# A change to a kernel

A Trainium2 kernel in raw Bass. Each change is traced through the code before it is run; then its result is given, and at the end why.

## The kernel

This version passes the check below. Parts that the changes do not touch are left out, as marked.

~~~python
from contextlib import ExitStack
import concourse.bass as bass
from concourse import mybir
F32 = mybir.dt.float32
F32R = mybir.dt.float32r
I32 = mybir.dt.int32
ALU = mybir.AluOpType
ACT = mybir.ActivationFunctionType
X = mybir.AxisListType.X
P = 128
EPS = 1e-5
MASKED = -1e30
MASKED_EXP = -3e38
class Unit:
    def __init__(self, pair, side):
        self.pair, self.side = pair, side
    def back(self, n):
        return Unit(self.pair + (self.side - n) // 2, (self.side - n) % 2)
    def times(self, n, plus=0):
        return self.pair * (2 * n) + (self.side * n + plus)
    def first(self):
        return isinstance(self.pair, int) and self.times(1) == 0
    def within(self, units):
        return not isinstance(self.pair, int) or 0 <= self.times(1) < units
# ... lines 25 to 27 left out
def build(nc, x, cond, mask, norm_scale, norm_bias, wq, bq, wk, bk, wv, bv, film_w, film_b,
          film_scale, film_bias, out_w, out_b, consts, out):
    B, T, D = x.shape
    E = cond.shape[1]
    HEAD = 16
    H = D // HEAD
    KD = D // P
# ... lines 35 to 37 left out
    UNITS = B * T // UT
    UB = UT // T
    TB = P // T
    PAIR = 2 * HEAD
    G = P // PAIR
    V0, K0, O0 = D, 2 * D, 3 * D
    ROWS = PAIR + 1
    STEPS = UNITS + 3
    LOOP = (4, UNITS - 2)
    assert KD == 2 and UB == 4 and P % T == 0 and H * HEAD == D
    x_u = x.rearrange("b t d -> (b t) d").rearrange("(u j p) d -> p u j d", j=TILES, p=P)
    out_u = out.rearrange("b t d -> (b t) d").rearrange("(u j p) d -> p u j d", j=TILES, p=P)
    with ExitStack() as ctx:
        def sb(name, shape, dt=F32):
            return ctx.enter_context(nc.sbuf_tensor(name, shape, dt))
        def sem(name):
            return ctx.enter_context(nc.semaphore(name))
        def bank(name):
            return ctx.enter_context(nc.psum_tensor(name, [P, 512], F32))
        MASK_C = TILES * PAIR
        const = sb("const", [P, P + MASK_C + P // HEAD])
        ident = const[:, 0:P]
        head_mask = const[:, P:P + MASK_C]
        head_ones = const[:, P + MASK_C:P + MASK_C + P // HEAD]
# ... lines 62 to 75 stand in the diff
        wv_full = sb("wv_full", [P, KD, D])
        o_bias = sb("o_bias", [P, D])
        b_rows = sb("b_rows", [ROWS, 2 * D], F32R)
        one_rows = sb("one_rows", [ROWS, P], F32R)
        kt_rows = sb("kt_rows", [65, D], F32R)
        tok_rows = sb("tok_rows", [65, B * T], F32R)
        MASK_P = B * T // P
        mask_raw = sb("mask_raw", [MASK_P, P], I32)
        mask_row = sb("mask_row", [MASK_P, P], F32R)
        film_raw = sb("film_raw", [P, KE, 2 * D])
        cond_s = sb("cond_s", [B, E])
        cond_t = sb("cond_t", [B, E])
# ... lines 88 to 95 stand in the diff
        def two(name, shape, dt=F32):
            return [sb(f"{name}{i}", shape, dt) for i in range(2)]
        xa = two("xa", [P, TILES, D])
        xr = two("xr", [P, TILES, D])
        bn = two("bn", [P, TILES, 6])
        mv = two("mv", [P, TILES, 2])
        var_e = two("var_e", [P, TILES])
        neg_rstd = two("neg_rstd", [P, TILES])
        rstd = two("rstd", [P, TILES])
        shift = two("shift", [P, TILES])
        z = two("z", [P, TILES, D])
        z_hi = two("z_hi", [P, KD, UT], F32R)
        z_lo = two("z_lo", [P, KD, UT], F32R)
        k_max = two("k_max", [P, KD * UB])
        k_sum = two("k_sum", [P, KD * UB])
# ... lines 111 to 123 left out
        mv2 = two("mv2", [P, TILES, 2])
        var_e2 = two("var_e2", [P, TILES])
        neg_rstd2 = two("neg_rstd2", [P, TILES])
        rstd2 = two("rstd2", [P, TILES])
        shift2 = two("shift2", [P, TILES])
        yn = two("yn", [P, TILES, D])
        h_scaled = two("h_scaled", [P, KD, UT])
        hp = two("hp", [P, KD, UT])
        th = two("th", [P, KD, UT])
        h2 = two("h2", [P, KD, UT])
        h_hi = two("h_hi", [P, KD, UT], F32R)
        h_lo = two("h_lo", [P, KD, UT], F32R)
        res = two("res", [P, TILES, D])
        ps_z, ps_k = bank("ps_z"), bank("ps_k")
        ps_qv, ps_t, ps_yo = (ctx.enter_context(nc.psum_tensor(name, [P, 2, 512], F32))
# ... lines 139 to 145 stand in the diff
        s_zeros, s_power, s_whi, s_split, s_nbw, s_brps, s_bfull, s_brdy, s_krows, s_maskrow = map(
            sem, ["s_zeros", "s_power", "s_whi", "s_split", "s_nbw", "s_brps", "s_bfull", "s_brdy",
                  "s_krows", "s_maskrow"])
        s_split_v = sem("s_split_v")
        s_maskf, s_bhi, s_ob, s_vbias, s_emb, s_embt = map(sem, ["s_maskf", "s_bhi", "s_ob", "s_vbias", "s_emb", "s_embt"])
        s_ctanh, s_csilu, s_ctps, s_ct, s_fps, s_f1, s_filmdone = map(
            sem, ["s_ctanh", "s_csilu", "s_ctps", "s_ct", "s_fps", "s_f1", "s_filmdone"])
        x_in = [sem("x_in0"), sem("x_in1")]
        r_in = [sem("r_in0"), sem("r_in1")]
        r_biased = sem("r_biased")
        stored = [sem("stored0"), sem("stored1")]
        bn_done, stats_x, var_x, rstd_x, neg_x, shift_x, z_done = map(
            sem, ["bn_done", "stats_x", "var_x", "rstd_x", "neg_x", "shift_x", "z_done"])
        zt_full, zhi_done, zlo_done = map(sem, ["zt_full", "zhi_done", "zlo_done"])
        kt_full, kmax_done, kexp_done, krec_done, ksoft_done = map(
            sem, ["kt_full", "kmax_done", "kexp_done", "krec_done", "ksoft_done"])
        qv_full, qmax_done, qsub_done, qexp_done, v_done = map(
            sem, ["qv_full", "qmax_done", "qsub_done", "qexp_done", "v_done"])
        t_full, t_read = map(sem, ["t_full", "t_read"])
        a_full, a_read, diag_act, diag_dve = map(sem, ["a_full", "a_read", "diag_act", "diag_dve"])
        y_full, qrec_done, y_read = map(sem, ["y_full", "qrec_done", "y_read"])
        bn2_done, stats_y, var_y, rstd_y, neg_y, shift_y, yn_done = map(
            sem, ["bn2_done", "stats_y", "var_y", "rstd_y", "neg_y", "shift_y", "yn_done"])
        h_full, film_mul, film_add, tanh_done, silu_done, hhi_done, hlo_done = map(
            sem, ["h_full", "film_mul", "film_add", "tanh_done", "silu_done", "hhi_done", "hlo_done"])
        o_full, res_done = map(sem, ["o_full", "res_done"])
# ... lines 172 to 176 left out
        def steps(engine, head, step, tail):
            head()
            for s in range(1, LOOP[0]):
                step(Unit(s // 2, s % 2))
            with engine.Fori(LOOP[0] // 2, LOOP[1] // 2) as pair:
                step(Unit(pair, 0))
                step(Unit(pair, 1))
            for s in range(LOOP[1], UNITS - 1):
                step(Unit(s // 2, s % 2))
            tail()
        first, second = Unit(0, 0), Unit(0, 1)
        fifth, fourth, third, penult, last_unit = [Unit((UNITS - n) // 2, (UNITS - n) % 2) for n in (5, 4, 3, 2, 1)]
        def o_of(bank):
            return bank[:].rearrange("p (j c) -> p j c", j=TILES)
        def diagonal(u, g):
            r = slice(g * PAIR, (g + 1) * PAIR)
            return (a_diag[u.side][r, :, :, :, r].rearrange("p i k j c -> p (i k j) c"),
                    a_pair[u.side][r].rearrange("p i k j c -> p (i k j) c"))
        @block.sync
        def _(sp):
            def load_x(u):
                if u.within(UNITS):
# ... lines 199 to 215 stand in the diff
            def step(s):
                load_x(s.back(-2))
                u = s.back(2)
                if u.within(UNITS):
                    wait(sp, res_done, u.times(1, -1))
                    sp.dma_start(xr[u.side][:], x_u[:, u.times(1)]).then_inc(r_in[u.side], 16)
                u = s.back(3)
                if u.within(UNITS):
                    wait(sp, res_done, u.times(1, 1))
                    sp.dma_start(out_u[:, u.times(1)], res[u.side][:]).then_inc(stored[u.side], 16)
            def tail():
                for s in range(UNITS - 1, STEPS):
                    step(Unit(s // 2, s % 2))
            steps(sp, lambda: step(first), step, tail)
            for side in range(2):
                sp.wait_ge(stored[side], 16 * UNITS // 2)
        @block.gpsimd
        def _(pool):
# ... lines 234 to 240 left out
            def scale_and_shift(u, stats, mv_t, var, var_done, scale, scale_done, negative, negative_done,
# ... lines 242 to 244 left out
                nc.gpsimd.tensor_scalar(var[u.side][:], mv_t[u.side][:, :, 1], EPS, None, ALU.add).then_inc(var_done, 1)
# ... lines 246 to 248 left out
                nc.gpsimd.tensor_scalar(negative[u.side][:], scale[u.side][:], -1.0, None,
                                        ALU.mult).then_inc(negative_done, 1)
                wait(pool, negative_done, u.times(1, 1))
                nc.gpsimd.tensor_tensor(offset[u.side][:], mv_t[u.side][:, :, 0], negative[u.side][:],
                                        ALU.mult).then_inc(offset_done, 1)
            def z_of(u):
                scale_and_shift(u, stats_x, mv, var_e, var_x, rstd, rstd_x, neg_rstd, neg_x, shift, shift_x, z_done)
                wait(pool, shift_x, u.times(1, 1))
                wait(pool, zt_full, u.times(1, -1))
                for j in range(TILES):
                    last = nc.gpsimd.tensor_scalar(z[u.side][:, j], xa[u.side][:, j], rstd[u.side][:, j:j + 1],
                                                   shift[u.side][:, j:j + 1], ALU.mult, ALU.add)
# ... lines 261 to 263 left out
            z_of(Unit(0, 0))
# ... lines 265 to 267 left out
            pool.wait_ge(s_whi, 2)
            nc.gpsimd.tensor_tensor(w_lo[:, :, V0:V0 + D], wv_full[:], w_hi[:, :, V0:V0 + D].bitcast(F32),
                                    ALU.subtract).then_inc(s_split_v, 1)
            z_of(Unit(0, 1))
# ... lines 272 to 274 left out
            def film_shift(u):
                wait(pool, film_mul, u.times(1, 1))
                wait(pool, silu_done, u.times(1, -1))
                nc.gpsimd.tensor_tensor(
                    hp[u.side][:].rearrange("p k (b t) -> p k b t", t=T),
                    h_scaled[u.side][:].rearrange("p k (b t) -> p k b t", t=T),
                    film_s[:, :, bass.ds(u.times(UB), UB), None].to_broadcast([P, KD, UB, T]),
                    ALU.add).then_inc(film_add, 1)
            def softmax_k(u):
                wait(pool, krec_done, u.times(1, 1))
                wait(pool, t_full, u.times(TILES, -TILES))
                nc.gpsimd.tensor_tensor(
                    k_soft[u.side][:].rearrange("p k (b t) -> p (k b) t", t=T),
                    k_exp[u.side][:].rearrange("p k (b t) -> p (k b) t", t=T),
                    k_rec[u.side][:, :, None].to_broadcast([P, KD * UB, T]), ALU.mult).then_inc(ksoft_done, 1)
            def silu_low(u):
                wait(pool, hhi_done, u.times(1, 1))
                wait(pool, o_full, u.times(1, -1))
                nc.gpsimd.tensor_tensor(h_lo[u.side][:], h2[u.side][:], h_hi[u.side][:].bitcast(F32),
                                        ALU.subtract).then_inc(hlo_done, 1)
            def bias_residual(u):
                if u.first():
                    pool.wait_ge(s_ob, 16)
                wait(pool, r_in[u.side], (u.pair + 1) * 16)
                nc.gpsimd.tensor_tensor(xr[u.side][:], xr[u.side][:], o_bias[:, None, :].to_broadcast([P, TILES, D]),
                                        ALU.add).then_inc(r_biased, 1)
            def step(s):
                of(s.back(2), y_scale)
                of(s.back(-2), z_of)
# ... lines 304 to 312 stand in the diff
                film_shift(third)
                bias_residual(third)
                silu_low(third)
                y_scale(penult)
                bias_residual(penult)
                y_scale(last_unit)
                silu_low(penult)
                bias_residual(last_unit)
            steps(pool, head, step, tail)
        @block.scalar
        def _(act):
            act.dma_start(const[:], consts).then_inc(s_const, 16)
            act.dma_start(w_raw[:, :, K0:K0 + D], wk.rearrange("(k p) n -> p k n", p=P)).then_inc(s_wk, 16)
            def weights_high(c):
                for k in range(KD):
                    last = nc.scalar.activation(w_hi[:, k, c:c + D], w_raw[:, k, c:c + D], ACT.Copy,
                                                scale=n_scale[:, k:k + 1])
                last.then_inc(s_whi, 1)
            def z_high(u):
                wait(act, zt_full, u.times(1, 1))
                wait(act, qv_full, u.times(TILES, -TILES))
                nc.scalar.activation(z_hi[u.side][:], ps_z[:].rearrange("p (k t) -> p k t", k=KD),
                                     ACT.Copy).then_inc(zhi_done, 1)
            act.wait_ge(s_cols, 1)
            act.wait_ge(s_wk, 16)
            weights_high(K0)
            act.wait_ge(s_maskf, 1)
# ... lines 340 to 349 stand in the diff
            def v_of(u, j):
                wait(act, qsub_done, u.times(TILES, j + 1))
                wait(act, a_full, u.times(1, -1))
                nc.scalar.activation(v[u.side][:, j], ps_qv[:, j, V0:V0 + D], ACT.Copy).then_inc(v_done, 1)
            def transposed(u):
                wait(act, y_full, u.times(1, -1))
                for j in range(TILES):
                    wait(act, t_full, u.times(TILES, j + 1))
                    nc.scalar.activation(qk_t[u.side][:, j].rearrange("p a k t -> p (a k t)"), ps_t[:, j],
                                         ACT.Copy).then_inc(t_read, 1)
            def y_normalised(u):
                wait(act, shift_y, u.times(1, 1))
                wait(act, h_full, u.times(1, -1))
                for j in range(TILES):
# ... lines 364 to 376 left out
            def diagonal_blocks(u):
                wait(act, a_read, u.times(1, 1))
                wait(act, y_full, u.times(1, -1))
                nc.scalar.activation(*diagonal(u, G - 1), ACT.Copy).then_inc(diag_act, 1)
# ... lines 381 to 387 left out
            def silu_high(u):
                wait(act, silu_done, u.times(1, 1))
                wait(act, o_full, u.times(1, -1))
                nc.scalar.activation(h_hi[u.side][:], h2[u.side][:], ACT.Copy).then_inc(hhi_done, 1)
            def step(s):
                of(s.back(1), transposed)
                of(s.back(-1), z_high)
                of(s.back(2), y_normalised)
                of(s, k_exponential)
                v_of(s, 0)
                of(s.back(1), diagonal_blocks)
                of(s.back(2), silu_tanh)
                q_exponential(s)
                v_of(s, 1)
                of(s.back(2), silu_high)
            def head():
                k_exponential(first)
# ... lines 405 to 410 stand in the diff
                v_of(first, 1)
                act.wait_ge(s_wo, 16)
                nc.scalar.activation(w_hi[:, :, O0:O0 + D], w_raw[:, :, O0:O0 + D], ACT.Copy,
                                     scale=0.5).then_inc(s_whi, 1)
            def tail():
                transposed(penult)
                k_exponential(last_unit)
                y_normalised(third)
                v_of(last_unit, 0)
                q_exponential(last_unit)
                v_of(last_unit, 1)
                diagonal_blocks(penult)
                silu_tanh(third)
                transposed(last_unit)
# ... lines 425 to 431 left out
        def _(dve):
# ... lines 433 to 443 left out
                stats(u, xa, x_in[u.side], [(u.pair + 1) * 16] * TILES, bn, bn_done)
            def x_mean(u):
                mean_variance(u, bn, bn_done, mv, shift_x, stats_x)
            def z_low(u):
                wait(dve, zhi_done, u.times(1, 1))
                nc.vector.tensor_tensor(z_lo[u.side][:], ps_z[:].rearrange("p (k t) -> p k t", k=KD),
                                        z_hi[u.side][:].bitcast(F32), ALU.subtract).then_inc(zlo_done, 1)
            def weights_low(c, at):
                dve.wait_ge(s_whi, at)
                for k in range(KD):
                    last = nc.vector.scalar_tensor_tensor(w_lo[:, k, c:c + D], w_raw[:, k, c:c + D],
                                                          n_scale[:, k:k + 1], w_hi[:, k, c:c + D].bitcast(F32),
                                                          ALU.mult, ALU.subtract)
                last.then_inc(s_split, 1)
# ... lines 458 to 465 stand in the diff
            last.then_inc(s_nbw, 1)
            dve.wait_ge(s_mask, 16)
            nc.vector.tensor_scalar(mask_row[:], mask_raw[:], 1.0, MASKED, ALU.is_equal, ALU.mult).then_inc(s_maskf, 1)
            weights_low(K0, 1)
# ... lines 470 to 476 stand in the diff
            nc.vector.tensor_tensor(b_full[:, kb], b_raw[:, kb], ps_yo[0:ROWS, 1, 0:D], ALU.add).then_inc(s_bfull, 1)
            dve.wait_ge(s_bfull, 1)
            nc.vector.tensor_copy(b_rows[:, kb], b_full[:, kb])
            nc.vector.tensor_copy(kt_rows[0:1, :], b_full[0:1, kb]).then_inc(s_bfull, 1)
# ... lines 481 to 502 stand in the diff
                wait(dve, qv_full, u.times(TILES, j + 1))
                nc.vector.tensor_reduce(q_max[u.side][:, j], q_of(j), X, ALU.max).then_inc(qmax_done, 1)
            def less_maximum(u, j):
                wait(dve, qmax_done, u.times(TILES, j + 1))
                wait(dve, qexp_done, u.times(1, -1))
                nc.vector.tensor_tensor(q_sub[u.side][:, j].rearrange("p (h c) -> p h c", c=HEAD), q_of(j),
                                        q_max[u.side][:, j, :, None].to_broadcast([P, H, HEAD]),
                                        ALU.subtract).then_inc(qsub_done, 1)
            def k_maximum(u):
                wait(dve, kt_full, u.times(1, 1))
                wait(dve, kexp_done, u.times(1, -1))
                nc.vector.tensor_reduce(k_max[u.side][:], ps_k[:].rearrange("p (n t) -> p n t", t=T), X,
                                        ALU.max, negate=True).then_inc(kmax_done, 1)
            def residual(u, bank):
                wait(dve, o_full, u.times(1, 1))
                wait(dve, r_biased, u.times(1, 1))
# ... lines 519 to 524 stand in the diff
                    h_scaled[u.side][:].rearrange("p k (b t) -> p k b t", t=T),
                    ps_t[:, :, 0:UT].rearrange("p k (b t) -> p k b t", t=T),
                    film_g[:, :, bass.ds(u.times(UB), UB), None].to_broadcast([P, KD, UB, T]),
                    ALU.mult).then_inc(film_mul, 1)
            def k_reciprocal(u):
                wait(dve, kexp_done, u.times(1, 1))
                wait(dve, ksoft_done, u.times(1, -1))
                nc.vector.reciprocal(k_rec[u.side][:], k_sum[u.side][:]).then_inc(krec_done, 1)
            def a_masked(u, bank=ps_yo):
                wait(dve, a_full, u.times(1, 1))
                wait(dve, diag_act, u.times(1, -1))
                wait(dve, diag_dve, u.times(1, -1))
                if u.first():
                    dve.wait_ge(s_vbias, 1)
                for k in range(KD):
                    last = nc.vector.scalar_tensor_tensor(
                        a_pair[u.side][:, :, k].rearrange("p i j c -> p i (j c)"),
                        bank[:, :, k * MASK_C:(k + 1) * MASK_C], v_bias[:, k:k + 1],
                        head_mask[:, None, :].to_broadcast([P, TB, MASK_C]),
                        ALU.add, ALU.mult)
# ... lines 545 to 551 left out
            def silu(u):
                wait(dve, tanh_done, u.times(1, 1))
                wait(dve, hlo_done, u.times(1, -1))
                nc.vector.scalar_tensor_tensor(h2[u.side][:].rearrange("p k t -> p (k t)"),
                                               th[u.side][:].rearrange("p k t -> p (k t)"), 1.0,
                                               hp[u.side][:].rearrange("p k t -> p (k t)"),
                                               ALU.add, ALU.mult).then_inc(silu_done, 1)
            def q_reciprocal(u):
                wait(dve, y_full, u.times(1, 1))
                nc.vector.reciprocal(q_rec[u.side][:].rearrange("p j (k h) -> p j k h", k=KD),
                                     ps_yo[:, :, 0:KD * YC].rearrange("p j (k c) -> p j k c", c=YC)[:, :, :, P:YC]
                                     ).then_inc(qrec_done, 1)
            def y_of(u):
                wait(dve, qrec_done, u.times(1, 1))
                wait(dve, yn_done, u.times(1, -1))
                for j in range(TILES):
                    nc.vector.tensor_tensor(
                        y[u.side][:, j].rearrange("p (k h c) -> p k h c", k=KD, c=HEAD),
                        ps_yo[:, j, 0:KD * YC].rearrange("p (k c) -> p k c", c=YC)[:, :, 0:P]
                        .rearrange("p k (h c) -> p k h c", c=HEAD),
                        q_rec[u.side][:, j].rearrange("p (k h) -> p k h", k=KD)[:, :, :, None]
                        .to_broadcast([P, KD, H // KD, HEAD]), ALU.mult).then_inc(y_read, 1)
                stats(u, y, y_read, [u.times(TILES, j + 1) for j in range(TILES)], bn2, bn2_done)
                mean_variance(u, bn2, bn2_done, mv2, shift_y, stats_y)
            def film_shift(u):
# ... lines 577 to 579 left out
                nc.vector.tensor_tensor(
                    hp[u.side][:].rearrange("p k (b t) -> p k b t", t=T),
                    h_scaled[u.side][:].rearrange("p k (b t) -> p k b t", t=T),
                    film_s[:, :, bass.ds(u.times(UB), UB), None].to_broadcast([P, KD, UB, T]),
                    ALU.add).then_inc(film_add, 1)
            def y_normalised(u):
                wait(dve, rstd_y, u.times(1, 1))
                wait(dve, h_full, u.times(1, -1))
                for j in range(TILES):
                    last = nc.vector.tensor_scalar(yn[u.side][:, j], y[u.side][:, j], mv2[u.side][:, j, 0:1],
                                                   rstd2[u.side][:, j:j + 1], ALU.subtract, ALU.mult)
                last.then_inc(yn_done, 1)
            def silu_low(u):
                wait(dve, hhi_done, u.times(1, 1))
                wait(dve, hlo_done, u.times(1, 0))
                wait(dve, o_full, u.times(1, -1))
                nc.vector.tensor_tensor(h_lo[u.side][:], h2[u.side][:], h_hi[u.side][:].bitcast(F32),
                                        ALU.subtract).then_inc(hlo_done, 1)
            def step(s):
# ... lines 599 to 605 stand in the diff
                if s.back(3).within(UNITS):
                    residual(s.back(3), ps_yo[:, :, 0:D])
                maximum(s, 0)
                less_maximum(s, 0)
                of(h, film_factor)
                a_masked(a)
                k_reciprocal(s)
# ... lines 613 to 625 stand in the diff
                dve.wait_ge(s_bhi, 1)
                nc.vector.tensor_tensor(b_rows[32:33, 0:D], b_full[32:33, 0:D], b_rows[32:33, 0:D].bitcast(F32),
                                        ALU.subtract).then_inc(s_brdy, 1)
                k_maximum(first)
                dve.wait_ge(s_ctanh, 1)
                nc.vector.scalar_tensor_tensor(cond_silu[:], cond_t[:], 1.0, cond_s[:], ALU.add,
                                               ALU.mult).then_inc(s_csilu, 1)
                maximum(first, 0)
                less_maximum(first, 0)
                x_stats(first.back(-2))
                x_mean(first.back(-2))
                k_reciprocal(first)
# ... lines 638 to 643 stand in the diff
                for side in range(2):
                    last = nc.vector.tensor_copy(
# ... lines 646 to 655 stand in the diff
                maximum(last_unit, 0)
                less_maximum(last_unit, 0)
                k_reciprocal(last_unit)
                maximum(last_unit, 1)
                less_maximum(last_unit, 1)
                film_factor(third)
                a_masked(penult)
                diagonal_blocks(penult, range(G - 1))
                silu(third)
                q_reciprocal(penult)
                y_of(penult)
                a_masked(last_unit, ps_qv)
                diagonal_blocks(last_unit, range(G))
                residual(third, o_of(ps_z))
                q_reciprocal(last_unit)
# ... lines 671 to 677 left out
                silu(last_unit)
                silu_low(last_unit)
                residual(penult, o_of(ps_k))
                residual(last_unit, o_of(ps_z))
            steps(dve, head, step, tail)
        @block.tensor
        def _(pe):
            def z_transposed(u):
                wait(pe, z_done, u.times(1, 1))
                wait(pe, zlo_done, u.times(1, 0))
                for k in range(KD):
                    for j in range(TILES):
                        last = nc.tensor.transpose(ps_z[:, k * UT + j * P:k * UT + (j + 1) * P],
                                                   z[u.side][:, j, k * P:(k + 1) * P], ident)
                last.then_inc(zt_full, 1)
# ... lines 693 to 722 stand in the diff
                if u.first():
                    pe.wait_ge(s_split, 2)
                    pe.wait_ge(s_split_v, 1)
                t = slice(j * P, (j + 1) * P)
                for k in range(KD):
                    for n, (a, w) in enumerate(parts(z_hi, z_lo, w_hi, w_lo)):
                        end = k == KD - 1 and n == 2
                        if end:
                            if u.first():
                                pe.wait_ge(s_brdy, 1)
                            nc.tensor.matmul(ps_qv[:, j, 0:D], one_rows[:], b_rows[:, 0:D], start=False, stop=False)
                        last = nc.tensor.matmul(ps_qv[:, j], a[u.side][:, k, t], w[:, k, 0:2 * D],
                                                start=k == 0 and n == 0, stop=end)
                last.then_inc(qv_full, 1)
            def k_transposed(u):
# ... lines 738 to 740 left out
                if u.first():
                    pe.wait_ge(s_split, 1)
                for c in range(KD):
                    dst = ps_k[:, c * UT:(c + 1) * UT]
                    ch = slice(K0 + c * P, K0 + (c + 1) * P)
                    for k in range(KD):
                        for n, (a, w) in enumerate(parts(z_hi, z_lo, w_hi, w_lo)):
                            nc.tensor.matmul(dst, w[:, k, ch], a[u.side][:, k], start=k == 0 and n == 0,
                                             stop=False)
                    if u.first():
# ... lines 751 to 756 left out
            def q_k_transposed(u):
# ... lines 758 to 760 left out
                for j in range(TILES):
                    wait(pe, t_read, u.times(TILES, j + 1 - TILES))
                    for k in range(KD):
                        nc.tensor.transpose(ps_t[:, j, k * P:(k + 1) * P],
                                            q_exp[u.side][:, j, k * P:(k + 1) * P], ident)
                    for k in range(KD):
                        last = nc.tensor.transpose(ps_t[:, j, D + k * P:D + (k + 1) * P],
                                                   k_soft[u.side][:, k, j * P:(j + 1) * P], ident)
                    last.then_inc(t_full, 1)
                if u.first():
                    pe.wait_ge(s_emb, 1)
                    nc.tensor.transpose(ps_yo[:, 1, 0:P], emb_rows[:], ident).then_inc(s_embt, 1)
            def projection(u, bank):
                wait(pe, hhi_done, u.times(1, 1))
                if u.first():
                    pe.wait_ge(s_split, 3)
                t = [slice(j * P, (j + 1) * P) for j in range(TILES)]
                for j in range(TILES):
                    dst = bank[:, j]
                    for n, (a, w) in enumerate(parts(h_hi, h_lo, w_hi, w_lo)):
                        if n == 2:
                            wait(pe, hlo_done, u.times(1, 1))
                        for k in range(KD):
                            last = nc.tensor.matmul(dst, a[u.side][:, k, t[j]], w[:, k, O0:O0 + D],
                                                    start=n == 0 and k == 0, stop=n == 2 and k == KD - 1)
                last.then_inc(o_full, 1)
            def y_transposed(u, last_t):
                wait(pe, yn_done, u.times(1, 1))
                for k in range(KD):
                    wait(pe, t_read, last_t.times(TILES, k + 1))
                    for j in range(TILES):
                        last = nc.tensor.transpose(ps_t[:, k, j * P:(j + 1) * P],
                                                   yn[u.side][:, j, k * P:(k + 1) * P], ident)
                last.then_inc(h_full, 1)
            def a_blocks(u, bank):
# ... lines 796 to 802 stand in the diff
                        for i in range(TB):
                            for g in range(G):
                                r = slice(i * T, (i + 1) * T)
                                c = slice(k * P + g * PAIR, k * P + (g + 1) * PAIR)
                                at = (k * TILES + j) * PAIR
                                last = nc.tensor.matmul(
                                    bank[g * PAIR:(g + 1) * PAIR, i, at:at + PAIR], v[u.side][r, j, c],
                                    qk_t[u.side][r, j, 1].rearrange("p k t -> p (k t)")[:, c],
                                    start=True, stop=True)
                last.then_inc(a_full, 1)
            def y_products(u):
                wait(pe, diag_dve, u.times(1, 1))
                for j in range(TILES):
                    for k in range(KD):
                        for i in range(TB):
                            r = slice(i * T, (i + 1) * T)
                            last = nc.tensor.matmul(ps_yo[r, j, k * YC:(k + 1) * YC],
# ... lines 820 to 822 left out
            def step(s):
                a, h, o = s.back(1), s.back(2), s.back(3)
                k_transposed(s)
                q_k_transposed(a)
                z_transposed(s.back(-1))
                if o.within(UNITS):
                    wait(pe, y_read, h.times(TILES, TILES))
                    projection(o, ps_yo[:, :, 0:D])
                qv(s, 0)
                if h.within(UNITS):
                    y_transposed(h, a)
                wait(pe, y_read, a.times(TILES, 0))
                wait(pe, res_done, o.times(1, 1))
                a_blocks(a, ps_yo)
                qv(s, 1)
                wait(pe, diag_act, a.times(1, 1))
# ... lines 839 to 844 stand in the diff
                qv(first, 1)
                pe.wait_ge(s_ct, 1)
                pe.wait_ge(s_film, 16)
                for k in range(KE):
                    for c in range(2 * KD):
                        last = nc.tensor.matmul(ps_yo[c * B:(c + 1) * B, 0, 0:P], condT[:, k],
                                                film_raw[:, k, c * P:(c + 1) * P], start=k == 0, stop=k == KE - 1)
                last.then_inc(s_fps, 1)
            def tail():
                k_transposed(last_unit)
                q_k_transposed(penult)
                wait(pe, y_read, third.times(TILES, TILES))
                projection(fourth, ps_yo[:, :, 0:D])
                for j in range(TILES):
# ... lines 859 to 861 left out
                a_blocks(penult, ps_yo)
# ... lines 863 to 900 left out
~~~

## The check

Each version is built for the chip and then run in the instruction-level simulator with its race detector on. The run must end, and the outputs must be finite and agree with the reference within bounds. A version can fail by a data race, a semaphore race, a deadlock, NaN or inf, wrong values, a read of memory that it has not written, or a refusal by the build. The simulator fills memory that was never written with NaN and refuses most reads of bytes that still belong to an earlier tile.

## Change 1, to the kernel above

~~~diff
--- before.py
+++ after.py
@@ -62,14 +62,13 @@
         w_raw = sb("w_raw", [P, KD, 4 * D])
         w_hi = sb("w_hi", [P, KD, 4 * D], F32R)
         w_lo = sb("w_lo", [P, KD, 4 * D], F32R)
-        VECS = 7 * KD
-        vec_rows = sb("vec_rows", [VECS, P])
-        cols = sb("cols", [P, VECS])
-        n_scale, n_bias, f_scale, f_bias = (cols[:, i * KD:(i + 1) * KD] for i in range(4))
-        emb_b = cols[:, 4 * KD:6 * KD]
-        v_raw = cols[:, 6 * KD:7 * KD]
+        norm_rows = sb("norm_rows", [2 * KD, P])
+        norm_cols = sb("norm_cols", [P, 2 * KD])
+        n_scale, n_bias = norm_cols[:, 0:KD], norm_cols[:, KD:2 * KD]
+        vec_rows = sb("vec_rows", [5 * KD, P])
+        cols = sb("cols", [P, 5 * KD])
+        f_scale, f_bias, emb_b, v_raw = (cols[:, i * KD:(i + n) * KD] for i, n in ((0, 1), (1, 1), (2, 2), (4, 1)))
         v_bias = sb("v_bias", [P, KD])
-        emb_b1 = sb("emb_b1", [P, 2 * KD])
         nb_wide = sb("nb_wide", [P, KD, ROWS])
         b_raw = sb("b_raw", [ROWS, 2 * D])
         b_full = sb("b_full", [ROWS, 2 * D])
@@ -88,8 +87,11 @@
         cond_silu = sb("cond_silu", [B, E])
         condT = sb("condT", [P, KE, B])
         emb_rows = sb("emb_rows", [P, P])
-        film_1 = sb("film_1", [P, KD, B])
-        film_2 = sb("film_2", [P, KD, B])
+        emb_bias = sb("emb_bias", [P, 2 * KD])
+        emb_t = sb("emb_t", [P, 2 * KD, B])
+        emb_half = sb("emb_half", [P, 2 * KD, B])
+        emb = sb("emb", [P, 2 * KD, B])
+        f_shift = sb("f_shift", [P, KD, B])
         film_g = sb("film_g", [P, KD, B])
         film_s = sb("film_s", [P, KD, B])
         power = sb("power", [P, TILES])
@@ -139,7 +141,8 @@
                               for name in ("ps_qv", "ps_t", "ps_yo"))
         A_COLS = TILES * KD * PAIR
         YC = P + G * 2
-        s_vec, s_vecps = sem("s_vec"), sem("s_vecps")
+        s_norm, s_normps, s_vec, s_vecs, s_bk, s_wq, s_wv, s_embcopy, s_f2 = map(
+            sem, ["s_norm", "s_normps", "s_vec", "s_vecs", "s_bk", "s_wq", "s_wv", "s_embcopy", "s_f2"])
         s_const, s_cols, s_wk, s_w, s_brow, s_wo, s_mask, s_cond, s_film = map(
             sem, ["s_const", "s_cols", "s_wk", "s_w", "s_brow", "s_wo", "s_mask", "s_cond", "s_film"])
         s_ones, s_diag0, s_tok, s_bq, s_heads = map(sem, ["s_ones", "s_diag0", "s_tok", "s_bq", "s_heads"])
@@ -199,17 +202,17 @@
                     wait(sp, z_done, u.times(1, -1))
                     sp.dma_start(xa[u.side][:], x_u[:, u.times(1)]).then_inc(x_in[u.side], 16)
             load_x(Unit(0, 0))
-            for i, vec, n in ((0, norm_scale, KD), (1, norm_bias, KD), (2, film_scale, KD), (3, film_bias, KD),
-                              (4, film_b, 2 * KD), (6, bv, KD)):
+            for i, vec in ((0, norm_scale), (1, norm_bias)):
+                sp.dma_start(norm_rows[i * KD:(i + 1) * KD, :], vec.rearrange("(k p) -> k p", p=P)).then_inc(s_norm, 16)
+            sp.dma_start(b_raw[:, D:2 * D], bk.rearrange("(a n) -> a n", a=1).to_broadcast([ROWS, D])).then_inc(s_bk, 16)
+            sp.dma_start(mask_raw[:], mask.rearrange("(a b) t -> a (b t)", a=MASK_P)).then_inc(s_mask, 16)
+            sp.dma_start(w_raw[:, :, 0:D], wq.rearrange("(k p) n -> p k n", p=P)).then_inc(s_wq, 16)
+            sp.dma_start(b_raw[:, 0:D], bq.rearrange("(a n) -> a n", a=1).to_broadcast([ROWS, D])).then_inc(s_brow, 16)
+            sp.dma_start(w_raw[:, :, V0:V0 + D], wv.rearrange("(k p) n -> p k n", p=P)).then_inc(s_wv, 16)
+            load_x(Unit(0, 1))
+            sp.dma_start(cond_s[:], cond).then_inc(s_cond, 16)
+            for i, vec, n in ((0, film_scale, KD), (1, film_bias, KD), (2, film_b, 2 * KD), (4, bv, KD)):
                 sp.dma_start(vec_rows[i * KD:i * KD + n, :], vec.rearrange("(k p) -> k p", p=P)).then_inc(s_vec, 16)
-            sp.dma_start(mask_raw[:], mask.rearrange("(a b) t -> a (b t)", a=MASK_P)).then_inc(s_mask, 16)
-            for c, w in ((0, wq), (V0, wv)):
-                sp.dma_start(w_raw[:, :, c:c + D], w.rearrange("(k p) n -> p k n", p=P)).then_inc(s_w, 16)
-            load_x(Unit(0, 1))
-            for i, w in enumerate((bq, bk)):
-                sp.dma_start(b_raw[:, i * D:(i + 1) * D], w.rearrange("(a n) -> a n", a=1).to_broadcast([ROWS, D])
-                             ).then_inc(s_brow, 16)
-            sp.dma_start(cond_s[:], cond).then_inc(s_cond, 16)
             sp.dma_start(film_raw[:], film_w.rearrange("(k p) n -> p k n", p=P)).then_inc(s_film, 16)
             sp.dma_start(w_raw[:, :, O0:O0 + D], out_w.rearrange("(k p) n -> p k n", p=P)).then_inc(s_wo, 16)
             sp.dma_start(o_bias[:], out_b.rearrange("(a n) -> a n", a=1).to_broadcast([P, D])).then_inc(s_ob, 16)
@@ -304,9 +307,28 @@
                 of(s.back(2), film_shift)
                 of(s, softmax_k)
                 of(s.back(2), bias_residual, silu_low)
+            def film_setup():
+                pool.wait_ge(s_vecs, 1)
+                for part, shift in ((0, 1.0), (1, 0.0)):
+                    last = nc.gpsimd.tensor_scalar(emb_bias[:, part * KD:(part + 1) * KD], emb_b[:, part * KD:(part + 1) * KD],
+                                                   shift, None, ALU.add)
+                last.then_inc(s_f1, 1)
+                pool.wait_ge(s_embcopy, 1)
+                nc.gpsimd.tensor_scalar(emb_half[:], emb_t[:], 0.5, None, ALU.mult).then_inc(s_f1, 1)
+                pool.wait_ge(s_f1, 2)
+                nc.gpsimd.tensor_tensor(emb[:], emb_half[:], emb_bias[:, :, None].to_broadcast([P, 2 * KD, B]),
+                                        ALU.add).then_inc(s_f1, 1)
+                pool.wait_ge(s_f1, 3)
+                nc.gpsimd.tensor_tensor(f_shift[:], emb[:, 0:KD], f_bias[:, :, None].to_broadcast([P, KD, B]),
+                                        ALU.mult).then_inc(s_f1, 1)
+                nc.gpsimd.tensor_tensor(film_g[:], emb[:, 0:KD], f_scale[:, :, None].to_broadcast([P, KD, B]),
+                                        ALU.mult).then_inc(s_filmdone, 1)
+                pool.wait_ge(s_f1, 4)
+                nc.gpsimd.tensor_tensor(film_s[:], f_shift[:], emb[:, KD:2 * KD], ALU.add).then_inc(s_filmdone, 1)
             def head():
                 softmax_k(first)
                 z_of(first.back(-2))
+                film_setup()
             def tail():
                 y_scale(third)
                 softmax_k(last_unit)
@@ -340,10 +362,11 @@
             act.wait_ge(s_tok, 1)
             act.dma_start(tok_rows[64:65, :].bitcast(F32), mask_row[:].bitcast(F32)).then_inc(s_maskrow, 16)
             z_high(Unit(0, 0))
-            act.wait_ge(s_w, 32)
+            act.wait_ge(s_wv, 16)
             for k in range(KD):
                 nc.scalar.activation(wv_full[:, k], w_raw[:, k, V0:V0 + D], ACT.Copy, scale=n_scale[:, k:k + 1])
             weights_high(V0)
+            act.wait_ge(s_wq, 16)
             weights_high(0)
             act.wait_ge(s_cond, 16)
             nc.scalar.activation(cond_t[:], cond_s[:], ACT.Tanh, scale=0.5).then_inc(s_ctanh, 1)
@@ -405,6 +428,7 @@
                 act.wait_ge(s_ctps, 1)
                 nc.scalar.activation(condT[:], ps_yo[:, 1, 0:KE * B].rearrange("p (k b) -> p k b", k=KE),
                                      ACT.Copy).then_inc(s_ct, 1)
+                nc.scalar.activation(cols[:], ps_yo[:, 1, P:P + 5 * KD], ACT.Copy).then_inc(s_vecs, 1)
                 z_high(second)
                 v_of(first, 0)
                 q_exponential(first)
@@ -458,8 +482,8 @@
             nc.vector.memset(tok_rows[:].bitcast(F32), 1.0).then_inc(s_tok, 1)
             x_stats(Unit(0, 0))
             x_mean(Unit(0, 0))
-            dve.wait_ge(s_vecps, 1)
-            nc.vector.tensor_copy(cols[:], ps_t[:, 0, 0:VECS]).then_inc(s_cols, 1)
+            dve.wait_ge(s_normps, 1)
+            nc.vector.tensor_copy(norm_cols[:], ps_t[:, 0, 0:2 * KD]).then_inc(s_cols, 1)
             dve.wait_ge(s_cols, 1)
             for k in range(KD):
                 last = nc.vector.tensor_copy(nb_wide[:, k], n_bias[:, k:k + 1].to_broadcast([P, ROWS]))
@@ -470,7 +494,7 @@
             z_low(Unit(0, 0))
             x_stats(Unit(0, 1))
             x_mean(Unit(0, 1))
-            dve.wait_ge(s_brow, 32)
+            dve.wait_ge(s_bk, 16)
             dve.wait_ge(s_brps, 1)
             dve.wait_ge(s_ones, 3)
             kb = slice(D, 2 * D)
@@ -481,22 +505,6 @@
             dve.wait_ge(s_bfull, 2)
             nc.vector.tensor_tensor(kt_rows[32:33, :], b_full[32:33, kb], b_rows[32:33, kb].bitcast(F32),
                                     ALU.subtract).then_inc(s_krows, 1)
-            def film_setup():
-                nc.vector.tensor_scalar(emb_b1[:], emb_b, 1.0, None, ALU.add).then_inc(s_f1, 1)
-                dve.wait_ge(s_f1, 1)
-                dve.wait_ge(s_embt, 1)
-                for k in range(KD):
-                    nc.vector.tensor_scalar(film_1[:, k], ps_yo[:, 1, k * B:(k + 1) * B], 0.5, emb_b1[:, k:k + 1],
-                                            ALU.mult, ALU.add)
-                    last = nc.vector.tensor_scalar(film_2[:, k], ps_yo[:, 1, (KD + k) * B:(KD + k + 1) * B], 0.5,
-                                                   emb_b[:, KD + k:KD + k + 1], ALU.mult, ALU.add)
-                last.then_inc(s_f1, 1)
-                dve.wait_ge(s_f1, 2)
-                for k in range(KD):
-                    nc.vector.tensor_scalar(film_g[:, k], film_1[:, k], f_scale[:, k:k + 1], None, ALU.mult)
-                    last = nc.vector.scalar_tensor_tensor(film_s[:, k], film_1[:, k], f_bias[:, k:k + 1],
-                                                          film_2[:, k], ALU.mult, ALU.add)
-                last.then_inc(s_filmdone, 1)
             def q_of(j):
                 return ps_qv[:, j, 0:D].rearrange("p (h c) -> p h c", c=HEAD)
             def maximum(u, j):
@@ -519,6 +527,8 @@
                 wait(dve, stored[u.side], u.pair * 16)
                 nc.vector.tensor_tensor(res[u.side][:], bank, xr[u.side][:], ALU.add).then_inc(res_done, 1)
             def film_factor(u):
+                if u.first():
+                    dve.wait_ge(s_filmdone, 1)
                 wait(dve, h_full, u.times(1, 1))
                 wait(dve, film_add, u.times(1, -1))
                 nc.vector.tensor_tensor(
@@ -599,7 +609,9 @@
                 a, h = s.back(1), s.back(2)
                 k_maximum(s)
                 if a.first():
-                    film_setup()
+                    dve.wait_ge(s_embt, 1)
+                    nc.vector.tensor_copy(emb_t[:], ps_yo[:, 1, 0:P].rearrange("p (c b) -> p c b", b=B)
+                                          ).then_inc(s_embcopy, 1)
                 of(s.back(-2), x_stats)
                 of(s.back(-1), z_low)
                 of(s.back(-2), x_mean)
@@ -613,13 +625,18 @@
                 diagonal_blocks(a, range(G - 1))
                 maximum(s, 1)
                 less_maximum(s, 1)
+                if h.first():
+                    dve.wait_ge(s_whi, 4)
+                    nc.vector.scalar_tensor_tensor(w_lo[:, :, O0:O0 + D], w_raw[:, :, O0:O0 + D], 0.5,
+                                                   w_hi[:, :, O0:O0 + D].bitcast(F32), ALU.mult,
+                                                   ALU.subtract).then_inc(s_split, 1)
                 of(h, silu)
                 q_reciprocal(a)
                 y_of(a)
             def head():
                 dve.wait_ge(s_brps, 2)
+                dve.wait_ge(s_brow, 16)
                 nc.vector.tensor_tensor(b_full[:, 0:D], b_raw[:, 0:D], ps_yo[0:ROWS, 0, 0:D], ALU.add).then_inc(s_bq, 1)
-                nc.vector.tensor_tensor(v_bias[:], v_raw, ps_yo[:, 0, D:D + KD], ALU.add).then_inc(s_vbias, 1)
                 dve.wait_ge(s_bq, 1)
                 nc.vector.tensor_copy(b_rows[:, 0:D], b_full[:, 0:D]).then_inc(s_bhi, 1)
                 weights_low(0, 3)
@@ -638,6 +655,9 @@
                 z_low(second)
                 maximum(first, 1)
                 less_maximum(first, 1)
+                dve.wait_ge(s_brps, 3)
+                dve.wait_ge(s_vecs, 1)
+                nc.vector.tensor_tensor(v_bias[:], v_raw, ps_yo[:, 0, D:D + KD], ALU.add).then_inc(s_vbias, 1)
                 dve.wait_ge(s_fps, 1)
                 nc.vector.tensor_copy(emb_rows[:], ps_yo[:, 0, 0:P]).then_inc(s_emb, 1)
                 dve.wait_ge(s_diag0, 1)
@@ -646,10 +666,6 @@
                         a_diag[side][:, :, :, :, P:YC].rearrange("p i k j h -> p (i k j) h"),
                         head_ones[:, None, :].to_broadcast([P, TB * TILES * KD, P // HEAD]))
                 last.then_inc(s_heads, 1)
-                dve.wait_ge(s_whi, 4)
-                nc.vector.scalar_tensor_tensor(w_lo[:, :, O0:O0 + D], w_raw[:, :, O0:O0 + D], 0.5,
-                                               w_hi[:, :, O0:O0 + D].bitcast(F32), ALU.mult,
-                                               ALU.subtract).then_inc(s_split, 1)
             def tail():
                 k_maximum(last_unit)
                 residual(fourth, ps_yo[:, :, 0:D])
@@ -693,30 +709,28 @@
             def parts(hi, lo, other_hi, other_lo):
                 return ((hi, other_hi), (hi, other_lo), (lo, other_hi))
             pe.wait_ge(s_const, 16)
-            pe.wait_ge(s_vec, 16 * 6)
-            nc.tensor.transpose(ps_t[:, 0, 0:VECS], vec_rows[:], ident[0:VECS, 0:VECS]).then_inc(s_vecps, 1)
-            z_transposed(Unit(0, 0))
+            pe.wait_ge(s_norm, 16 * 2)
+            nc.tensor.transpose(ps_t[:, 0, 0:2 * KD], norm_rows[:], ident[0:2 * KD, 0:2 * KD]).then_inc(s_normps, 1)
             pe.wait_ge(s_nbw, 1)
             pe.wait_ge(s_wk, 16)
             for k in range(KD):
                 last = nc.tensor.matmul(ps_yo[0:ROWS, 1, 0:D], nb_wide[:, k], w_raw[:, k, K0:K0 + D],
                                         start=k == 0, stop=k == KD - 1)
             last.then_inc(s_brps, 1)
-            pe.wait_ge(s_w, 32)
+            z_transposed(Unit(0, 0))
+            pe.wait_ge(s_wq, 16)
             for k in range(KD):
-                nc.tensor.matmul(ps_yo[0:ROWS, 0, 0:D], nb_wide[:, k], w_raw[:, k, 0:D], start=k == 0, stop=k == KD - 1)
-            for c in range(KD):
-                for k in range(KD):
-                    last = nc.tensor.matmul(ps_yo[:, 0, D + c:D + c + 1], w_raw[:, k, V0 + c * P:V0 + (c + 1) * P],
-                                            n_bias[:, k:k + 1], start=k == 0, stop=k == KD - 1)
+                last = nc.tensor.matmul(ps_yo[0:ROWS, 0, 0:D], nb_wide[:, k], w_raw[:, k, 0:D], start=k == 0, stop=k == KD - 1)
             last.then_inc(s_brps, 1)
             def cond_transposed():
                 pe.wait_ge(s_bq, 1)
                 pe.wait_ge(s_csilu, 1)
                 for k in range(KE):
-                    last = nc.tensor.transpose(ps_yo[:, 1, k * B:(k + 1) * B], cond_silu[:, k * P:(k + 1) * P],
+                    nc.tensor.transpose(ps_yo[:, 1, k * B:(k + 1) * B], cond_silu[:, k * P:(k + 1) * P],
                                                ident[0:B, 0:B])
-                last.then_inc(s_ctps, 1)
+                pe.wait_ge(s_vec, 16 * 4)
+                nc.tensor.transpose(ps_yo[:, 1, P:P + 5 * KD], vec_rows[:], ident[0:5 * KD, 0:5 * KD]
+                                    ).then_inc(s_ctps, 1)
             def qv(u, j):
                 wait(pe, qsub_done, u.times(TILES, j + 1 - TILES))
                 wait(pe, v_done, u.times(TILES, j + 1 - TILES))
@@ -796,7 +810,8 @@
                 wait(pe, t_read, u.times(TILES, TILES))
                 wait(pe, v_done, u.times(TILES, TILES))
                 if u.first():
-                    pe.wait_ge(s_filmdone, 1)
+                    pe.wait_ge(s_embcopy, 1)
+                    pe.wait_ge(s_vbias, 1)
                     pe.wait_ge(s_heads, 1)
                 for j in range(TILES):
                     for k in range(KD):
@@ -839,6 +854,13 @@
                 y_products(a)
             def head():
                 k_transposed(first)
+                pe.wait_ge(s_bq, 1)
+                pe.wait_ge(s_wv, 16)
+                for c in range(KD):
+                    for k in range(KD):
+                        last = nc.tensor.matmul(ps_yo[:, 0, D + c:D + c + 1], w_raw[:, k, V0 + c * P:V0 + (c + 1) * P],
+                                                n_bias[:, k:k + 1], start=k == 0, stop=k == KD - 1)
+                last.then_inc(s_brps, 1)
                 qv(first, 0)
                 z_transposed(second)
                 cond_transposed()
~~~

### Trace

1. The hunks in order.
- Buffers: `cols` splits into `norm_cols` (4 columns) and `cols` (10 columns). `emb_b1` goes. `emb_bias`, `emb_t`, `emb_half`, `emb` and `f_shift` replace `film_1` and `film_2`.
- Semaphores: `s_norm`, `s_normps`, `s_vecs`, `s_bk`, `s_wq`, `s_wv`, `s_embcopy` and `s_f2` are new.
- SP: loads are reordered, each weight and bias getting its own semaphore.
- Pool: `film_setup` is added at the end of `head`.
- ACT: waits are split into `s_wv` and `s_wq`; `cols` is copied from bank 1 of `ps_yo`.
- DVE: `norm_cols` is copied; the wait becomes `s_bk`; `film_setup` goes; `film_factor` waits on `s_filmdone`; `emb_t` is copied in step 1; `w_lo` for `O0` moves to step 2; the `v_bias` read moves to late in `head`.
- PE: a norm transpose replaces the big one; `z_transposed(Unit(0, 0))` moves down; the value-bias matmuls move into `head`; the vector transpose joins `cond_transposed`; `a_blocks` waits on `s_embcopy` and `s_vbias`.

2. Vector layout. The loads place film_scale at rows 0-1, film_bias at 2-3, film_b at 4-7 and bv at 8-9. The views `(0, 1), (1, 1), (2, 2), (4, 1)` give columns 0-1, 2-3, 4-7 and 8-9. They match. Norm has two DMAs and a wait of 32; vec has four and a wait of 64. Both need every increment, so the counts agree.

3. Renamed weight waits. `w_raw` at V0 is read by ACT after `s_wv` and by PE after `pe.wait_ge(s_wv, 16)`. The wq columns are read after `s_wq` on ACT and PE, and by DVE after `s_whi` 3. `b_raw[:, kb]` follows `s_bk`; `b_raw[:, 0:D]` follows `s_brow` 16. No printed wait on `s_w` remains. Some of the engines' setup lines are left out, so a leftover wait there cannot be excluded.

4. Could the startup deadlock? DVE gives `s_nbw` before it needs z. PE then makes the K bias row and runs `z_transposed(Unit(0, 0))`, which needs Pool's `z_done`. ACT's `z_high` and DVE's `z_low` follow. PE's wq product takes `s_brps` to 2; DVE reads it and raises `s_bq`. PE `head` waits for `s_bq` after `k_transposed(first)`, and DVE raises it before `k_maximum(first)`, so there is no cycle. `cond_transposed` needs `s_csilu`, which DVE raises before `maximum(first, 0)`. ACT's `z_high(second)` comes after `s_ctps`, and PE raises that after `z_transposed(second)`. The chain moves forward.

5. Could `film_setup` on Pool block the others? It waits for `s_embcopy`, raised by DVE in step 1 after `k_maximum` of unit 1 and `s_embt`. PE raises `s_embt` in `q_k_transposed(first)`, which needs `softmax_k(first)`. Pool runs that, and `z_of` for unit 2, before `film_setup`. No cycle forms. Operands are all SBUF, since `emb_t` is a DVE copy; that respects the PSUM page of the Trainium skill, which bars GPSIMD from PSUM.

6. Film arithmetic. `emb_bias` adds 1.0 to the first half and 0.0 to the second. `emb` is 0.5 times the product plus that bias. `film_g` = emb0 * f_scale, and `film_s` = emb0 * f_bias + emb1. The old code computed the same. `emb_t` views 128 columns as (c b). The full-height `emb_rows`, filled by four blocks of B rows, implies B = 32 and c = 4, so shapes agree. `s_f1` is raised only by Pool, reaching 1 to 4 in order.

7. Is `film_s` ready for `film_shift`? `film_factor` waits only for `s_filmdone` 1, which covers `film_g`. The first `film_shift` waits for `film_mul` 1, which follows `h_full` 1. PE's step 2 runs `q_k_transposed` of unit 1 before that, and its `k_soft` comes from a Pool instruction issued after `film_s`. A later Pool completion therefore stands behind the read; nothing breaks here.

8. Move of `w_lo` for O0. It now runs at step 2 (`h.first()`, a plain Python unit since the loop starts at 4) and raises `s_split` to 3. PE's `projection(first)` at step 3 waits for 3. DVE does not need that projection first. Fine.

9. Bank 1 of `ps_yo`. The K bias row is read by DVE before `s_csilu`, and the transposes wait for `s_csilu`. ACT then reads `condT` and `cols`, raising `s_vecs`. PE's next write there is the `emb_rows` transpose, after `s_emb`; DVE waits `s_vecs` 1 before giving `s_emb`. The columns P to P+9 stay clear of the condition as long as KE*B is at most 128; E is not printed. DVE's copy to `emb_t` is closed by `pe.wait_ge(s_embcopy, 1)` in `a_blocks`.

10. Bank 0 of `ps_yo`. The Q bias row sits at columns 0:256, and the value-bias product at 256:258. PE waits `s_bq` before the value product, so DVE's Q row read is over by then. The value product raises `s_brps` to 3. The next PE write to bank 0 is the film product:
`last = nc.tensor.matmul(ps_yo[c * B:(c + 1) * B, 0, 0:P], condT[:, k], ...)`.
Does anything hold it until DVE has read `ps_yo[:, 0, D:D + KD]`? The printed waits are `pe.wait_ge(s_ct, 1)` and `pe.wait_ge(s_film, 16)`.

11. Tracing `s_ct`: ACT raises it after `s_ctps`; PE raises that after `s_csilu`, `s_bq` and `s_vec`. DVE raises `s_csilu` before `maximum(first, 0)`. In the old code the `v_bias` read stood ahead of `s_csilu`, so the chain covered it. Now the DVE order is csilu, maximum and less_maximum for j=0, x_stats, x_mean, k_reciprocal, z_low(second), maximum and less_maximum for j=1, waits for `s_brps` 3 and `s_vecs`, and only then the `v_bias` read.

12. Could `qv(first, 1)` supply the missing order? Its waits are `qsub_done` and `v_done` at 2-2 = 0, both trivial. DVE's `maximum(first, 1)` waits for its `qv_full` 2, so the `v_bias` read comes after PE has finished that product, while PE is already free to start the film matmuls. `s_vbias` is waited by PE only in `a_blocks`, later. `s_film` is a DMA completion and says nothing about DVE. The read and the film writes are therefore unordered.

13. Does it matter when columns 0:128 and 256:258 differ? The PSUM page says a TensorE write and a VectorE read on one bank and quadrant at once collide, whatever the columns. The four film blocks cover all four quadrants, and DVE reads all 128 partitions. `start` clears only written-bits, so the value bytes survive; the fault is the bank conflict, not the numbers. The kernel elsewhere separates same-bank readers: `v_of` waits for `qsub_done` before reading the other half of its bank.

14. Remaining places: the norm transpose in `ps_t` is read long before the next `ps_t` write, since z depends on other chains but `q_k_transposed` needs weights scaled by `norm_cols`. `v_raw` follows `s_vecs` on DVE. Both close.

15. Weighing: no deadlock and no wrong formula follow from the printed lines. The one fault is the unordered `v_bias` read against the film matmuls in bank 0 of `ps_yo`. An order-based detector should report it; a late film DMA could hide it from one that only sees overlap in time. The forecast is a data race of the bank-conflict kind.

Verdict before the run: it fails with a data race (chance of passing: 22 in 100).

### Result

The version failed with a data race.

~~~text
PsumBankConflict: PSUM bank conflict (core 0): DVE READ(ps_yo) and the earlier PE WRITE(ps_yo) both use PSUM bank 6, partitions 0-31, and nothing orders them: the earlier instruction is PE instruction #63 and engine DVE is only synchronized with PE instructions through #50.
Prior Instruction I-1354 :  PE Matmult out=[dt.float32@ps_yo_set:[[1024, 32], [1, 128]]] in=[dt.float32@film_raw_set+1536:[[2048, 128], [1, 128]], dt.float32@condT_set+96:[[128, 128], [1, 32]]] start_tensor_calc=False stop_tensor_calc=True tile_size=(128, 32) tile_position=(0, 0) 
Current Instruction I-795 : DVE TensorTensor wait:S[s_vecs]>=1 out=[dt.float32@v_bias_set:[[2, 128], [1, 2]]] in=[dt.float32@cols_set+8:[[10, 128], [1, 2]], dt.float32@ps_yo_set+256:[[1024, 128], [1, 2]]] op=AluOpType.add  update:S[s_vbias]++1
~~~

## Trying a fix

Steps 10 to 13 found this fault: DVE I-795, which reads `ps_yo_set+256` and raises `s_vbias`, is unordered against PE #63 (I-1354), a film matmul in bank 6, DVE knowing PE only through #50. The film matmuls have to wait for `s_vbias`.

~~~diff
--- before.py
+++ after.py
@@ -867,4 +867,5 @@
                 qv(first, 1)
                 pe.wait_ge(s_ct, 1)
+                pe.wait_ge(s_vbias, 1)
                 pe.wait_ge(s_film, 16)
                 for k in range(KE):
~~~

The film matmuls now start after the `v_bias` read has completed. A deadlock is the new risk, but DVE needs from PE only `s_brps` 3, `qv_full` 2 and the earlier transposes, all issued before this wait, and asks for `s_fps` only after raising `s_vbias`. The count stays 1, and the later waits still hold. A second conflict hidden behind the first, perhaps in left-out lines, remains possible, but the printed readers of both `ps_yo` banks are closed. Chance of passing: 88 in 100.

The patched version passed the check.

The run confirms that `pe.wait_ge(s_vbias, 1)` cures the conflict without a deadlock; it was not run on a chip. Given up is any overlap of the film matmuls with DVE's work up to the `v_bias` read. "have to wait for `s_vbias`" is too strict: DVE waiting for `s_fps` before the read would also order the pair. "only `s_brps` 3, `qv_full` 2" omits `kt_full` 1, also raised before the new wait.

## Why change 1 failed

The rule comes from the Trainium skill's PSUM page: a TensorE write and a VectorE read of one bank and quadrant must be ordered, even on different columns. In the kernel before the change the `v_bias` read stood before `s_csilu`, on which `s_ctps`, `s_ct` and the film matmuls depend.

A chip would be harmed if the two overlap (not run): that page gives error 1004 and wrong reads. Whether they overlap in time is not shown.

The trace in hindsight. Steps 10 to 13 decided it, and their conclusion holds. Step 12's list of the waits of `qv(first, 1)` is short: the first unit also waits for `s_split` 2, `s_split_v` 1 and `s_brdy` 1. DVE raises `s_split` 2 and `s_brdy` before the `v_bias` read and Pool raises `s_split_v`, so none of them orders the pair. Step 13's "not the numbers" holds only for the stored bytes, since a read that collides can itself return wrong values. Step 1's "each weight and bias getting its own semaphore" is too wide: the two norm vectors share `s_norm`, and `film_scale`, `film_bias`, `film_b` and `bv` share `s_vec`, as step 2 counts them. The message shows `condT` rows of 128, so KE*B is 128, which settles step 9's doubt about columns P to P+9. Steps 5 and 7 rest on waits of `q_k_transposed` in left-out lines. Step 14's norm transpose is closed by printed ones: PE waits for `s_nbw` right after it, and DVE raises `s_nbw` after the copy into `norm_cols`. Step 3 left a leftover `s_w` wait open; the patched version ran to the end, so none blocks it. Step 15's late film DMA was a guess about other detectors.

To carry over. When a PSUM read is moved later on its engine, check whether an earlier semaphore from that engine was what held back the next TensorE write to the same bank, other columns included.
